# A change to a kernel

A Trainium2 kernel in Tile for eight cores. Each change is traced through the code before it is run; then its result is given, and at the end why.

## The inputs

From the reference program:

~~~python
kernel_name = 'mk_sandwich_d1_jaxref_r4_893377'
~~~

The reference program's inputs, by name, type and shape, before any split over the cores:

~~~text
L0_attn_x: bfloat16 [16, 512, 256]
L0_attn_qkv_w: bfloat16 [256, 768]
L0_attn_qkv_b: bfloat16 [768]
L0_attn_rq_w: bfloat16 [256, 64]
L0_attn_rq_b: bfloat16 [64]
L0_attn_rkv_w: bfloat16 [256, 128]
L0_attn_rkv_b: bfloat16 [128]
L0_attn_rout_w: bfloat16 [64, 256]
L0_attn_rout_b: bfloat16 [256]
L0_attn_out_w: bfloat16 [256, 256]
L0_attn_out_b: bfloat16 [256]
L0_attn_gl_w: bfloat16 [16, 1]
L0_attn_gr_w: bfloat16 [16, 1]
L0_ffn_gate_w: bfloat16 [8, 256]
L0_ffn_w_gate: bfloat16 [8, 256, 352]
L0_ffn_w_up: bfloat16 [8, 256, 352]
L0_ffn_w_down: bfloat16 [8, 352, 256]
L0_ffn_sw_gate: bfloat16 [256, 704]
L0_ffn_sw_up: bfloat16 [256, 704]
L0_ffn_sw_down: bfloat16 [704, 256]
~~~

## The kernel

This version passes the check below. Parts that the changes do not touch are left out, as marked.

~~~python
import concourse.bass as bass
import concourse.tile as tile
from concourse import mybir
BF = mybir.dt.bfloat16
F32 = mybir.dt.float32
I32 = mybir.dt.int32
U32 = mybir.dt.uint32
U16 = mybir.dt.uint16
A = mybir.AluOpType
ACT = mybir.ActivationFunctionType
X = mybir.AxisListType.X
NT = 8
EPS = 1e-5
def input_shard_spec():
    return {"L0_attn_x": (("core_a", "core_b", "hbm"), None, None)}
def kernel(tc, ins, outs):
# ... lines 17 to 25 stand in the diff
            return psA.tile([128, 512], F32, name="pA", tag="pA")
        def bankB(dt=F32):
            return psB.tile([128, 512 if dt is F32 else 1024], dt, name="pB", tag="pB")
        x = sb.tile([128, NT, 256], BF, name="x")
        xin = ins["L0_attn_x"].rearrange("b (t p) d -> p (b t) d", p=128)
# ... lines 31 to 38 left out
        brow = sb.tile([1, 768 + 64 + 128 + 256 + 32], BF, name="brow")
        O_RQ, O_RKV, O_OUT, O_GL, O_GR = 768, 832, 960, 1216, 1232
        nc.sync.dma_start(out=brow[:, 0:768], in_=ins["L0_attn_qkv_b"].rearrange("(o f) -> o f", o=1))
        nc.sync.dma_start(out=brow[:, O_RQ:O_RQ + 64], in_=ins["L0_attn_rq_b"].rearrange("(o f) -> o f", o=1))
        nc.sync.dma_start(out=brow[:, O_RKV:O_RKV + 128], in_=ins["L0_attn_rkv_b"].rearrange("(o f) -> o f", o=1))
        nc.sync.dma_start(out=brow[:, O_OUT:O_OUT + 256], in_=ins["L0_attn_out_b"].rearrange("(o f) -> o f", o=1))
        nc.sync.dma_start(out=brow[:, O_GL:O_GL + 16], in_=ins["L0_attn_gl_w"].rearrange("f o -> o f"))
        nc.sync.dma_start(out=brow[:, O_GR:O_GR + 16], in_=ins["L0_attn_gr_w"].rearrange("f o -> o f"))
# ... lines 47 to 52 left out
        wo = sb.tile([128, 2, 256], BF, name="wo")
        nc.scalar.dma_start(out=wo[:], in_=ins["L0_attn_out_w"].rearrange("(k p) f -> p k f", p=128))
# ... lines 55 to 61 left out
        wed = sb.tile([128, 8, 3, 256], BF, name="wed")
        def load_ffn():
# ... lines 64 to 66 left out
            nc.sync.dma_start(out=swd[0:64, 5], in_=ins["L0_ffn_sw_down"][640:704])
            nc.sync.dma_start(out=weg[:].rearrange("p e k f -> p (e k) f"), in_=ins["L0_ffn_w_gate"].rearrange("e (k p) f -> p (e k) f", p=128))
            nc.sync.dma_start(out=weu[:].rearrange("p e k f -> p (e k) f"), in_=ins["L0_ffn_w_up"].rearrange("e (k p) f -> p (e k) f", p=128))
            for j in range(2):
                nc.sync.dma_start(out=wed[:, :, j], in_=ins["L0_ffn_w_down"][:, 128 * j:128 * j + 128].rearrange("e p f -> p e f"))
# ... lines 72 to 78 stand in the diff
        ident = sb.tile([128, 128], BF, name="ident")
        G.affine_select(ident[:], ones[:, 0:128], pattern=[[1, 128]], compare_op=A.is_equal, fill=0.0, base=0, channel_multiplier=-1)
        identf = sb.tile([128, 128], F32, name="identf")
        G.affine_select(identf[:], onesf[:], pattern=[[1, 128]], compare_op=A.is_equal, fill=0.0, base=0, channel_multiplier=-1)
        big = sb.tile([128, 256], BF, name="big")
        V.memset(big[:], 3.0e38)
        mmask = sb.tile([128, 256], BF, name="mmask")
        G.affine_select(mmask[:, 0:128], big[:, 0:128], pattern=[[1, 128]], compare_op=A.is_gt, fill=0.0, base=0, channel_multiplier=-1)
        G.affine_select(mmask[:, 128:256], big[:, 128:256], pattern=[[-1, 128]], compare_op=A.is_ge, fill=0.0, base=0, channel_multiplier=1)
        V.memset(mmask[0:1, 128:129], 0.0)
# ... lines 89 to 95 stand in the diff
        G.affine_select(z0[:], onec[:], pattern=[[0, 1]], compare_op=A.is_equal, fill=0.0, base=0, channel_multiplier=1)
        z8 = sb.tile([128, 1], F32, name="z8")
        G.affine_select(z8[:], onec[:], pattern=[[0, 1]], compare_op=A.is_ge, fill=0.0, base=-8, channel_multiplier=1)
        pc = sb.tile([128, 16], BF, name="pc")
        V.memset(pc[:], 0.125)
        poolm = sb.tile([128, 16], BF, name="poolm")
        G.affine_select(poolm[:], pc[:], pattern=[[-8, 16]], compare_op=A.is_ge, fill=0.0, base=0, channel_multiplier=1)
        G.affine_select(poolm[:], poolm[:], pattern=[[8, 16]], compare_op=A.is_ge, fill=0.0, base=7, channel_multiplier=-1)
        mhalf = sb.tile([128, 8], F32, name="mhalf")
# ... lines 105 to 113 stand in the diff
            V.tensor_copy(bpad[:, j, :, 0:16], brow[:, j * 256:(j + 1) * 256].rearrange("p (h d) -> p h d", d=16))
        pb = bankB()
        for j in range(8):
            T.matmul(pb[:, j:j + 1], lhsT=bpad[:].rearrange("p a h d -> p (a h d)")[:, j * 128:(j + 1) * 128], rhs=ones[0:1, 0:1], start=True, stop=True)
# ... lines 118 to 130 left out
        V.tensor_copy(brp[:, 0, :, 0:16], brow[:, O_RQ:O_RQ + 64].rearrange("p (h d) -> p h d", d=16))
        V.tensor_copy(brp[:, 1, :, 0:16], brow[:, O_RKV:O_RKV + 64].rearrange("p (h d) -> p h d", d=16))
        V.tensor_copy(brp[:, 2, :, 0:16], brow[:, O_RKV + 64:O_RKV + 128].rearrange("p (h d) -> p h d", d=16))
        pb = bankB()
        for j in range(3):
            T.matmul(pb[:, j:j + 1], lhsT=brp[:, j].rearrange("p h d -> p (h d)"), rhs=ones[0:1, 0:1], start=True, stop=True)
        brqk = sb.tile([128, 3], F32, name="brqk")
        V.tensor_copy(brqk[:], pb[:, 0:3])
        pb = bankB()
        T.matmul(pb[:, 0:32], lhsT=ones[0:1, 0:128], rhs=brow[:, O_GL:O_GL + 32], start=True, stop=True)
        glr = sb.tile([128, 32], F32, name="glr")
# ... lines 142 to 148 stand in the diff
            V.tensor_copy(dst[:, :, 16], red[0:n])
            V.tensor_copy(dst[:, :, 0:16], sv)
        wve = sb.tile([128, 2, 16, 17], BF, name="wve")
        for k in range(2):
            ext(wve[:, k], wqkv[:, k, 512:768], 128, 0)
        bve = sb.tile([1, 16, 17], BF, name="bve")
        ext(bve[:], brow[:, 512:768], 1, 0)
        wroe = sb.tile([128, 16, 17], BF, name="wroe")
        ext(wroe[:], wro[:], 128, 16)
        bre = sb.tile([1, 16, 17], BF, name="bre")
        ext(bre[:], brr[:], 1, 16)
        pbt = bankB(BF)
        for k in range(2):
            T.transpose(pbt[:, k * 8:(k + 1) * 8], gw[:, k * 128:(k + 1) * 128], ident[0:8, 0:8])
        gwT = sb.tile([128, 2, 8], F32, name="gwT")
        V.tensor_copy(gwT[:].rearrange("p k e -> p (k e)"), pbt[:, 0:16])
        mv1 = sb.tile([128, NT, 2], F32, name="mv1")
        rs1 = sb.tile([128, NT], F32, name="rs1")
        xn = sb.tile([128, NT, 256], BF, name="xn", tag="xnm")
        xnT = sb.tile([128, 2, 1024], BF, name="xnT")
        qT = sb.tile([128, 4, 1024], BF, name="qT", tag="qy")
        kT = sb.tile([128, 4, 1024], BF, name="kT", tag="ky")
        vx = sb.tile([128, NT, 16, 18], BF, name="vx")
        V.memset(vx[:, :, :, 17:18], 1.0)
        rqT = sb.tile([128, 1024], BF, name="rqT")
        poolT = sb.tile([128, 2, 128], BF, name="poolT")
        rkbd = sb.tile([128, 2, 4, 64], BF, name="rkbd")
        G.memset(rkbd[:], 0.0)
        rvbd = sb.tile([128, 2, 4, 64], BF, name="rvbd")
        G.memset(rvbd[:], 0.0)
        rvo = sb.tile([128, 2, 2, 272], BF, name="rvo")
        def rstd(out, var):
            n = var.shape[-1]
            tmp = wk.tile([128, 8], F32, name="lnv", bufs=4)
            G.tensor_scalar(tmp[:, 0:n], var, EPS, None, A.add)
            G.tensor_tensor(out, tmp[:, 0:n], mhalf[:, 0:n], A.pow)
        def stage_a(b):
            for t in range(4 * b, 4 * b + 4):
                st = wk.tile([128, 6], F32, name="st", bufs=4)
# ... lines 188 to 193 left out
            pt = bankB(BF)
            pp = bankB()
            for k in range(2):
                if k:
                    pt = bankB(BF)
# ... lines 199 to 204 left out
            for g in range(4):
                for j, (wp, dst) in enumerate(((wqp, qT), (wkp, kT))):
                    pq = bankB()
                    for k in range(2):
                        T.matmul(pq[:], lhsT=wp[:, k, 4 * g:4 * g + 4].rearrange("p h d -> p (h d)"), rhs=xnT[:, k, bs], start=(k == 0), stop=(k == 1))
                    bias = bqk[:, j * 4 + g:j * 4 + g + 1]
                    if j == 0:
                        S.activation(dst[:, g, bs], pq[:], ACT.Identity, bias=bias)
                    else:
                        V.tensor_scalar(dst[:, g, bs], pq[:], bias, None, A.add)
            for i in range(4):
                t = 4 * b + i
                pv = bankB()
                for k in range(2):
                    T.matmul(pv[:, 0:272], lhsT=xnT[:, k, t * 128:(t + 1) * 128], rhs=wve[:, k].rearrange("p h d -> p (h d)"), start=(k == 0), stop=False)
                T.matmul(pv[:, 0:272], lhsT=ones[0:1, 0:128], rhs=bve[:].rearrange("p h d -> p (h d)"), start=False, stop=True)
                S.copy(vx[:, t, :, 0:17], pv[:, 0:272].rearrange("p (h d) -> p h d", d=17))
            pr = bankB()
            for k in range(2):
                T.matmul(pr[:], lhsT=wrqp[:, k].rearrange("p h d -> p (h d)"), rhs=xnT[:, k, bs], start=(k == 0), stop=(k == 1))
            V.tensor_scalar(rqT[:, bs], pr[:], brqk[:, 0:1], None, A.add)
            pr = bankB()
            for k in range(2):
                T.matmul(pr[:, 0:64], lhsT=wrkp[:, k].rearrange("p h d -> p (h d)"), rhs=poolT[:, k, b * 64:(b + 1) * 64], start=(k == 0), stop=(k == 1))
            for h in range(4):
                V.tensor_scalar(rkbd[32 * h:32 * h + 32, b, h], pr[32 * h:32 * h + 32, 0:64], brqk[32 * h:32 * h + 32, 1:2], None, A.add)
            pr = bankB()
            for k in range(2):
                T.matmul(pr[:, 0:64], lhsT=wrvp[:, k].rearrange("p h d -> p (h d)"), rhs=poolT[:, k, b * 64:(b + 1) * 64], start=(k == 0), stop=(k == 1))
            for h in range(4):
                V.tensor_scalar(rvbd[32 * h:32 * h + 32, b, h], pr[32 * h:32 * h + 32, 0:64], brqk[32 * h:32 * h + 32, 2:3], None, A.add)
            for j in range(2):
# ... lines 237 to 301 stand in the diff
                o = pv[:, h * 18:(h + 1) * 18]
                g, hh = divmod(h, 4)
                s = 8 * (g // 2) + 2 * hh + g % 2
# ... lines 305 to 376 stand in the diff
        e1024 = sb.tile([128, 8], F32, name="e1024")
        G.iota(e1024[:], pattern=[[1024, 8]], base=0, channel_multiplier=0, allow_small_or_imprecise_dtypes=True)
        thr = sb.tile([128, 8, 8], F32, name="thr")
        G.iota(thr[:], pattern=[[0, 8], [128, 8]], base=0, channel_multiplier=0, allow_small_or_imprecise_dtypes=True)
        bio = sb.tile([128, NB], F32, name="bio")
        G.iota(bio[:], pattern=[[1, NB]], base=0, channel_multiplier=0, allow_small_or_imprecise_dtypes=True)
        prow = sb.tile([128, 1], F32, name="prow")
        G.iota(prow[:], pattern=[[0, 1]], base=0, channel_multiplier=1, allow_small_or_imprecise_dtypes=True)
        for t in range(NT):
            for c in range(2):
                G.iota(xrow[:, t, c, 256:258].bitcast(U32), pattern=[[0, 1]], base=1024 * c + 128 * t, channel_multiplier=1)
        ustr = sb.tile([128, 128], BF, name="ustr")
        G.affine_select(ustr[:], ones[:, 0:128], pattern=[[1, 128]], compare_op=A.is_gt, fill=0.0, base=0, channel_multiplier=-1)
        M = sb.tile([128, NT, 8], BF, name="M")
        pos = sb.tile([128, NT, 2], U32, name="pos")
        xbuf = dram.tile([8192, 260], U16, name="xbuf")
        ybuf = dram.tile([2048, 256], BF, name="ybuf")
        scat = []
        zrow = sb.tile([128, 260], U16, name="zrow")
        V.memset(zrow[:], 0)
        nc.sync.dma_start(out=xbuf[:].rearrange("(p r) c -> p r c", p=128), in_=zrow[:].unsqueeze(1).to_broadcast([128, 64, 260]))
        def route(ts):
            n = len(ts)
            t0 = ts[0]
            tt = slice(t0, t0 + n)
            m8 = wk.tile([128, n, 8], F32, name="m8")
            i8 = wk.tile([128, n, 8], U32, name="i8")
            for j in range(n):
                V.max(m8[:, j], lgs[:, t0 + j])
                V.max_index(i8[:, j], m8[:, j], lgs[:, t0 + j])
            i8f = wk.tile([128, n, 2], F32, name="i8f")
            V.tensor_copy(i8f[:], i8[:, :, 0:2])
            M1 = wk.tile([128, n, 8], F32, name="M1")
            M2 = wk.tile([128, n, 8], F32, name="M2")
            ib = iota8[:].unsqueeze(1).to_broadcast([128, n, 8])
            V.tensor_tensor(M1[:], ib, i8f[:, :, 0:1].to_broadcast([128, n, 8]), A.is_equal)
            V.tensor_tensor(M2[:], ib, i8f[:, :, 1:2].to_broadcast([128, n, 8]), A.is_equal)
            V.tensor_tensor(M[:, tt], M1[:], M2[:], A.add)
            pr = bankB()
            for j, t in enumerate(ts):
                o = pr[:, j * 8:j * 8 + 8]
                for u in range(t):
                    T.matmul(o, lhsT=ones[:, 0:128], rhs=M[:, u], start=(u == 0), stop=False)
                T.matmul(o, lhsT=ustr[:], rhs=M[:, t], start=(t == 0), stop=True)
            R = wk.tile([128, n, 8], F32, name="R")
            V.tensor_tensor(R[:], pr[:, 0:8 * n].rearrange("p (t e) -> p t e", e=8), e1024[:].unsqueeze(1).to_broadcast([128, n, 8]), A.add)
            V.tensor_tensor(M1[:], M1[:], R[:], A.mult)
            V.tensor_tensor(M2[:], M2[:], R[:], A.mult)
            pf_ = wk.tile([128, n, 2], F32, name="posf")
            V.tensor_reduce(pf_[:, :, 0], M1[:], X, A.add)
            V.tensor_reduce(pf_[:, :, 1], M2[:], X, A.add)
            V.tensor_copy(pos[:, tt], pf_[:])
            ex = wk.tile([128, n, 8], F32, name="ex")
            V.tensor_tensor(ex[:], m8[:], m8[:, :, 0:1].to_broadcast([128, n, 8]), A.subtract)
            S.activation(ex[:], ex[:], ACT.Exp)
            zz = wk.tile([128, n], F32, name="zz")
            V.tensor_reduce(zz[:], ex[:], X, A.add)
            den = wk.tile([128, n], F32, name="den")
            V.tensor_tensor(den[:], ex[:, :, 0], ex[:, :, 1], A.add)
            V.scalar_tensor_tensor(den[:], zz[:], 1e-20, den[:], A.mult, A.add)
            V.reciprocal(den[:], den[:])
            for c in range(2):
                V.scalar_tensor_tensor(xrow[:, tt, c, 258:260].bitcast(F32).rearrange("p t o -> p (t o)"), ex[:, :, c], 2.5, den[:], A.mult, A.mult)
        def dispatch(t):
            for c in range(2):
                ins_ = G.indirect_dma_start(out=xbuf[:], out_offset=bass.IndirectOffsetOnAxis(ap=pos[:, t, c:c + 1], axis=0), in_=xrow[:, t, c], in_offset=None)
                for o in scat:
                    tc.declare_no_dep(ins_.ins, o.ins, reason="rows of different assignments are different rows")
                scat.append(ins_)
        def slow_attention():
            mask2 = wk.tile([128, 256], BF, name="mask2", bufs=1)
            zz = wk.tile([128, 256], BF, name="zz2", bufs=1)
            V.memset(zz[:], 0.0)
            G.affine_select(mask2[:, 0:128], zz[:, 0:128], pattern=[[1, 128]], compare_op=A.is_ge, fill=-3.0e38, base=0, channel_multiplier=-1)
            V.memset(mask2[:, 0:1], -3.0e38)
# ... lines 452 to 457 stand in the diff
                for h in range(16):
                    g, hh = divmod(h, 4)
# ... lines 460 to 510 stand in the diff
        badb = wk.tile([128, 1], BF, name="badb")
        V.tensor_tensor(badb[:], bad[:, 0:1], bad[:, 1:2], A.add)
        pb = bankB()
        T.matmul(pb[0:1, 0:1], lhsT=badb[:], rhs=ones[:, 0:1], start=True, stop=True)
        badi = sb.tile([1, 1], I32, name="badi")
        V.tensor_copy(badi[:], pb[0:1, 0:1])
# ... lines 517 to 524 stand in the diff
        cnt = sb.tile([128, 8], F32, name="cnt")
        V.tensor_copy(cnt[:], pc_[:, 0:8])
        g8 = wk.tile([128, 8, 8], F32, name="g8")
        V.tensor_tensor(g8[:], cnt[:].unsqueeze(2).to_broadcast([128, 8, 8]), thr[:], A.is_gt)
        nbk = wk.tile([128, 8], F32, name="nbk")
# ... lines 530 to 536 stand in the diff
        V.tensor_tensor(ge[:], ge[:], nbk[:].unsqueeze(1).to_broadcast([128, NB, 8]), A.mult)
        jb = wk.tile([128, NB], F32, name="jb")
        V.tensor_reduce(jb[:], ge[:], X, A.add)
        V.tensor_tensor(jb[:], bio[:], jb[:], A.subtract)
        V.tensor_tensor(ge[:], iota8[:].unsqueeze(1).to_broadcast([128, NB, 8]), eb[:].unsqueeze(2).to_broadcast([128, NB, 8]), A.is_equal)
        V.tensor_tensor(ge[:], ge[:], cnt[:].unsqueeze(1).to_broadcast([128, NB, 8]), A.mult)
        nr = wk.tile([128, NB], F32, name="nr")
        V.tensor_reduce(nr[:], ge[:], X, A.add)
        V.scalar_tensor_tensor(nr[:], jb[:], -128.0, nr[:], A.mult, A.add)
        oob = sb.tile([128, NB], F32, name="oob")
        V.tensor_scalar(oob[:], nr[:], prow[:], 1.0e6, A.is_le, A.mult)
# ... lines 548 to 550 left out
        V.tensor_scalar(jb[:], jb[:], 7.0, 128.0, A.min, A.mult)
        V.tensor_copy(tab[:, 0, 0:NB], eb[0:1])
        V.scalar_tensor_tensor(tab[:, 1, 0:NB], eb[0:1], 1024.0, jb[0:1], A.mult, A.add)
        ysh = sb.tile([128, NT, 256], F32, name="ysh", tag="qy")
        for b in range(2):
            bs = slice(512 * b, 512 * b + 512)
            hs = wk.tile([128, 6, 512], BF, name="hs", bufs=1)
            for f in range(6):
                n = min(128, 704 - f * 128)
                pg, pu = bankA(), bankA()
# ... lines 561 to 567 stand in the diff
                t = 4 * b + i
                po = bankB()
                for f in range(6):
                    n = min(128, 704 - f * 128)
                    T.matmul(po[:, 0:256], lhsT=hs[0:n, f, i * 128:(i + 1) * 128], rhs=swd[0:n, f], start=(f == 0), stop=(f == 5))
                S.copy(ysh[:, t], po[:, 0:256])
        _, ev = nc.values_load_multi_w_load_instructions(tab[0:1, 0, 0:NB], engines=[mybir.EngineType.PE], min_val=0, max_val=7, skip_runtime_bounds_check_because="clamped to 0..7 when the table is built")
# ... lines 575 to 603 stand in the diff
            for o in yscat:
                tc.declare_no_dep(ins_.ins, o.ins, reason="rows of different assignments are different rows")
            yscat.append(ins_)
        mine = sb.tile([128, NT, 256], BF, name="mine", tag="xnm")
        every = sb.tile([128, 8, NT, 256], BF, name="every", tag="big32")
        mv3 = sb.tile([128, NT, 2], F32, name="mv3")
        rs3 = sb.tile([128, NT], F32, name="rs3")
        y2 = sb.tile([128, 2, NT, 256], BF, name="y2", tag="ky")
        for c in range(2):
            nc.sync.dma_start(out=y2[:, c], in_=ybuf[c * 1024:(c + 1) * 1024, :].rearrange("(t p) d -> p t d", p=128))
        for t in range(NT):
            st = wk.tile([128, 6], F32, name="st", bufs=4)
            V.tensor_tensor(y2[:, 0, t], y2[:, 0, t], y2[:, 1, t], A.add)
            V.tensor_tensor(ysh[:, t], y2[:, 0, t], ysh[:, t], A.add)
            V.bn_stats(st[:], ysh[:, t])
            V.bn_aggr(mv3[:, t], st[:])
        rstd(rs3[:], mv3[:, :, 1])
        for t in range(NT):
            cc_ = wk.tile([128, 1], F32, name="cc_")
            V.scalar_tensor_tensor(cc_[:], mv3[:, t, 0:1], rs3[:, t:t + 1], c1[:, t:t + 1], A.mult, A.add)
            V.tensor_scalar(ysh[:, t], ysh[:, t], rs3[:, t:t + 1], cc_[:], A.mult, A.subtract)
            V.tensor_tensor(mine[:, t], ysh[:, t], x2[:, t], A.add)
        with tc.collective(replica_groups=[list(range(8))], shared_outs=[every[:]], sems=1) as cc:
            (recv,) = cc.sems
            cc.remote_dma_broadcast_einops(every[:].rearrange("p r t d -> p r (t d)"), mine[:].rearrange("p t d -> p (t d)"), remote_sem=recv, repeat="R p f -> S p R f")
            cc.wait_inc(recv, 16, acquire=[every[:]])
        of = outs[0].rearrange("b s d -> (b s) d")
        for r in range(8):
            nc.sync.dma_start(out=of[r * 1024:(r + 1) * 1024, :].rearrange("(t p) d -> p t d", p=128), in_=every[:, r])
~~~

## The check

Each version is built for the chip and then run in the instruction-level simulator with its race detector on. The run must end, and the outputs must be finite and agree with the reference within bounds. A version can fail by a data race, a semaphore race, a deadlock, NaN or inf, wrong values, a read of memory that it has not written, or a refusal by the build. The simulator fills memory that was never written with NaN and refuses most reads of bytes that still belong to an earlier tile. Tile gives a tile its slot at its first write; tiles of one tag take their slots in the order in which the code first writes them, while other ready work may be reordered; a deadlock over slots is found when the kernel is built.

## Change 1, to the kernel above

~~~diff
--- before.py
+++ after.py
@@ -17,9 +17,9 @@
     nc = tc.nc
     V, S, G, T = nc.vector, nc.scalar, nc.gpsimd, nc.tensor
     sb = tc.sbuf_pool(name="sb", bufs=1)
-    wk = tc.sbuf_pool(name="wk", bufs=2)
-    psA = tc.psum_pool(name="psA", bufs=3)
-    psB = tc.psum_pool(name="psB", bufs=5)
+    wk = tc.sbuf_pool(name="wk", bufs=3)
+    psA = tc.psum_pool(name="psA", bufs=4)
+    psB = tc.psum_pool(name="psB", bufs=4)
     dr = tc.tile_pool(name="dram", bufs=1, space=bass.MemoryType.DRAM)
     with sb as sb, wk as wk, psA as psA, psB as psB, dr as dram:
         def bankA():
@@ -72,7 +72,7 @@
             nc.sync.dma_start(out=wed[:, :, 2], in_=ins["L0_ffn_w_down"][:, 224:352].rearrange("e p f -> p e f"))
             G.memset(wed[0:32, :, 2], 0.0)
         load_ffn()
-        ones = sb.tile([128, 512], BF, name="ones")
+        ones = sb.tile([128, 128], BF, name="ones")
         V.memset(ones[:], 1.0)
         onesf = sb.tile([128, 128], F32, name="onesf")
         V.memset(onesf[:], 1.0)
@@ -89,7 +89,7 @@
         zf = sb.tile([128, 16], BF, name="zf")
         V.memset(zf[:], 0.0)
         lmask = sb.tile([128, 16], BF, name="lmask")
-        G.affine_select(lmask[:], zf[:], pattern=[[-8, 16]], compare_op=A.is_ge, fill=-30000.0, base=-8, channel_multiplier=1)
+        G.affine_select(lmask[:], zf[:], pattern=[[-8, 16]], compare_op=A.is_ge, fill=-1e30, base=-8, channel_multiplier=1)
         onec = sb.tile([128, 1], F32, name="onec")
         V.memset(onec[:], 1.0)
         z0 = sb.tile([128, 1], F32, name="z0")
@@ -105,9 +105,9 @@
         V.memset(mhalf[:], -0.5)
         wqp = sb.tile([128, 2, 16, 32], BF, name="wqp")
         wkp = sb.tile([128, 2, 16, 32], BF, name="wkp")
-        G.memset(wqp[:], 0.0)
-        G.memset(wkp[:], 0.0)
-        bpad = sb.tile([1, 2, 16, 32], BF, name="bpad")
+        V.memset(wqp[:], 0.0)
+        V.memset(wkp[:], 0.0)
+        bpad = wk.tile([1, 2, 16, 32], BF, name="bpad", tag="kb2", bufs=5)
         V.memset(bpad[:], 0.0)
         for j, wp in ((0, wqp), (1, wkp)):
             G.tensor_copy(wp[:, :, :, 0:16], wqkv[:, :, j * 256:(j + 1) * 256].rearrange("p k (h d) -> p k h d", d=16))
@@ -142,7 +142,7 @@
         V.tensor_copy(glr[:], pb[:, 0:32])
         def ext(dst, src, n, off):
             sv = src.rearrange("p (h d) -> p h d", d=16)
-            tmp = wk.tile([128, 16, 16], F32, name="exttmp")
+            tmp = wk.tile([128, 16, 16], F32, name="exttmp", tag="kb2", bufs=5)
             V.tensor_tensor(tmp[0:n], sv, glr[0:n, off:off + 16].unsqueeze(1).to_broadcast([n, 16, 16]), A.mult)
             red = wk.tile([128, 16], F32, name="extred")
             V.tensor_reduce(red[0:n], tmp[0:n], X, A.add)
@@ -237,65 +237,96 @@
                 pr = bankB()
                 T.matmul(pr[:, 0:272], lhsT=rvbd[:, b, 2 * j:2 * j + 2].rearrange("p h l -> p (h l)"), rhs=wroe[:].rearrange("p h d -> p (h d)"), start=True, stop=True)
                 S.copy(rvo[:, b, j], pr[:, 0:272])
-        sums = sb.tile([128, NT, 16], F32, name="sums")
+        sums = sb.tile([128, NT, 16, 2], F32, name="sums")
         x2 = sb.tile([128, NT, 256], F32, name="x2")
         c1 = sb.tile([128, NT], F32, name="c1")
         xn2T = sb.tile([128, 2, 1024], BF, name="xn2T")
         lgs = sb.tile([128, NT, 8], F32, name="lgs")
         xrow = sb.tile([128, NT, 2, 260], U16, name="xrow")
         PT = sb.tile([128, 4, 16, 256], BF, name="PT", tag="big32")
-        def latent(t):
-            b, i = divmod(t, 4)
-            nl = 16 * (i + 1)
+        amask = sb.tile([128, 2, 256], BF, name="amask")
+        G.affine_select(amask[:, 0, 0:128], zf[:, 0:1].to_broadcast([128, 128]), pattern=[[1, 128]], compare_op=A.is_gt, fill=-1e30, base=0, channel_multiplier=-1)
+        G.affine_select(amask[:, 0, 128:256], zf[:, 0:1].to_broadcast([128, 128]), pattern=[[-1, 128]], compare_op=A.is_ge, fill=-1e30, base=0, channel_multiplier=1)
+        V.memset(amask[0:1, 0, 128:129], -1e30)
+        V.tensor_copy(amask[:, 1], amask[:, 0])
+        lm2 = sb.tile([128, 2, 4, 32], BF, name="lm2")
+        V.memset(lm2[:], 0.0)
+        V.memset(lm2[:, 0, :, 16:32], -1e30)
+        V.tensor_copy(lm2[:, 0, :, 0:16], lmask[:].unsqueeze(1).to_broadcast([128, 4, 16]))
+        V.tensor_copy(lm2[:, 1, :, 16:32], lmask[:].unsqueeze(1).to_broadcast([128, 4, 16]))
+        pnz = sb.tile([128, 2, 8, 64], BF, name="pnz")
+        G.memset(pnz[:], 0.0)
+        rem3 = sb.tile([128, 2, 16, 17], BF, name="rem3")
+        def latent(p):
+            b, i0 = p // 2, 2 * (p % 2)
+            nl = 16 * (i0 + 2)
             ps = bankB()
-            psv = ps[:, 0:4 * nl].rearrange("p (h l) -> p h l", h=4)
-            T.matmul(psv, lhsT=rqT[:, t * 128:(t + 1) * 128], rhs=rkbd[:, b, :, 0:nl], start=True, stop=False)
-            T.matmul(psv[:, :, nl - 16:nl], lhsT=ident[:], rhs=lmask[:].unsqueeze(1).to_broadcast([128, 4, 16]), start=False, stop=True)
-            mx = wk.tile([128, 4], F32, name="lmx")
+            psa = ps[:, 0:8 * nl].rearrange("p (a h l) -> p a h l", a=2, h=4)
+            psv = ps[:, 0:8 * nl].rearrange("p (a l) -> p a l", a=8)
+            for a in range(2):
+                t = 2 * p + a
+                T.matmul(psa[:, a], lhsT=rqT[:, t * 128:(t + 1) * 128], rhs=rkbd[:, b, :, 0:nl], start=(a == 0), stop=False)
+            T.matmul(psv[:, :, nl - 32:nl], lhsT=ident[:], rhs=lm2[:].rearrange("p a h l -> p (a h) l"), start=False, stop=True)
+            mx = wk.tile([128, 8], F32, name="lmx")
             V.tensor_reduce(mx[:], psv, X, A.max)
-            dl = wk.tile([128, 4, 64], F32, name="ldl")
-            V.tensor_tensor(dl[:, :, 0:nl], psv, mx[:].unsqueeze(2).to_broadcast([128, 4, nl]), A.subtract)
-            pl = wk.tile([128, 4, 64], BF, name="lp")
+            dl = wk.tile([128, 8, 64], F32, name="ldl", tag="kb2", bufs=5)
+            V.tensor_tensor(dl[:, :, 0:nl], psv, mx[:].unsqueeze(2).to_broadcast([128, 8, nl]), A.subtract)
+            pl = wk.tile([128, 8, 64], BF, name="lp", tag="kb1", bufs=13)
             S.activation(pl[:, :, 0:nl], dl[:, :, 0:nl], ACT.Exp, scale=0.25)
-            sm = wk.tile([128, 4], F32, name="lsm")
+            sm = wk.tile([128, 8], F32, name="lsm")
             V.tensor_reduce(sm[:], pl[:, :, 0:nl], X, A.add)
             V.reciprocal(sm[:], sm[:])
-            if i == 0:
-                V.tensor_scalar(sm[:], sm[:], z8[:], None, A.mult)
-            pn = wk.tile([128, 4, 64], BF, name="lpn")
-            if nl < 64:
-                G.memset(pn[:, :, nl:64], 0.0)
-            V.tensor_tensor(pn[:, :, 0:nl], pl[:, :, 0:nl], sm[:].unsqueeze(2).to_broadcast([128, 4, nl]), A.mult)
+            if i0 == 0:
+                V.tensor_scalar(sm[:, 0:4], sm[:, 0:4], z8[:], None, A.mult)
+                pn = pnz[:, b]
+            else:
+                pn = wk.tile([128, 8, 64], BF, name="lpn", tag="kb1", bufs=13)[:]
+            V.tensor_tensor(pn[:, :, 0:nl], pl[:, :, 0:nl], sm[:].unsqueeze(2).to_broadcast([128, 8, nl]), A.mult)
             pt = bankB(BF)
-            for j in range(2):
+            for j in range(4):
                 T.transpose(pt[:, j * 128:(j + 1) * 128], pn[:, 2 * j:2 * j + 2].rearrange("p h l -> p (h l)"), ident[:])
-            pT = wk.tile([128, 2, 128], BF, name="lpT")
-            S.copy(pT[:].rearrange("p a q -> p (a q)"), pt[:, 0:256])
-            pr = bankB()
-            for j in range(2):
-                T.matmul(pr[:, 0:272], lhsT=pT[:, j], rhs=rvo[:, b, j], start=(j == 0), stop=False)
-            T.matmul(pr[:, 0:272], lhsT=ones[0:1, 0:128], rhs=bre[:].rearrange("p h d -> p (h d)"), start=False, stop=True)
-            return pr[:, 0:272].rearrange("p (h d) -> p h d", d=17)
+            pT = wk.tile([128, 4, 128], BF, name="lpT", tag="kb1", bufs=13)
+            S.copy(pT[:].rearrange("p a q -> p (a q)"), pt[:, 0:512])
+            rem = rem3 if p == 3 else wk.tile([128, 2, 16, 17], BF, name="rem", tag="kb1", bufs=13)
+            for a in range(2):
+                pr = bankB()
+                for j in range(2):
+                    T.matmul(pr[:, 0:272], lhsT=pT[:, 2 * a + j], rhs=rvo[:, b, j], start=(j == 0), stop=False)
+                T.matmul(pr[:, 0:272], lhsT=ones[0:1, 0:128], rhs=bre[:].rearrange("p h d -> p (h d)"), start=False, stop=True)
+                S.copy(rem[:, a].rearrange("p h d -> p (h d)"), pr[:, 0:272])
+            return rem
         def scores(t):
             b, i = divmod(t, 4)
             w = 256 if i < 3 else 128
             for gp in range(2):
                 for hh in range(4):
                     ps = bankA()
+                    psv = ps[:].rearrange("p (s q) -> p s q", s=2)
                     rows = slice(32 * hh, 32 * hh + 32)
+                    premask = hh < 2
+                    if premask:
+                        T.matmul(psv[:, :, 0:w], lhsT=ident[:], rhs=amask[:, :, 0:w], start=True, stop=False)
                     for gi in range(2):
-                        T.matmul(ps[:, gi * 256:gi * 256 + w], lhsT=kT[rows, gp * 2 + gi, t * 128:(t + 1) * 128], rhs=qT[rows, gp * 2 + gi, t * 128:t * 128 + w], start=True, stop=True)
+                        T.matmul(psv[:, gi, 0:w], lhsT=kT[rows, gp * 2 + gi, t * 128:(t + 1) * 128], rhs=qT[rows, gp * 2 + gi, t * 128:t * 128 + w], start=not premask, stop=(not premask or gi == 1))
                     so = gp * 8 + hh * 2
                     d = PT[:, t % 4, so:so + 2, 0:w]
-                    S.activation(d, ps[:].rearrange("p (s q) -> p s q", s=2)[:, :, 0:w], ACT.Exp, scale=0.25)
-                    if hh == 3 or (hh == 1 and gp == 1):
+                    S.activation(d, psv[:, :, 0:w], ACT.Exp, scale=0.25)
+                    if premask:
+                        continue
+                    if hh == 3 and gp == 1:
                         V.tensor_tensor(d, d, mmask[:, 0:w].unsqueeze(1).to_broadcast([128, 2, w]), A.min)
                     else:
                         G.affine_select(d[:, :, 0:128], d[:, :, 0:128], pattern=[[0, 2], [1, 128]], compare_op=A.is_gt, fill=0.0, base=0, channel_multiplier=-1)
                         if w == 256:
                             G.affine_select(d[:, :, 128:256], d[:, :, 128:256], pattern=[[0, 2], [-1, 128]], compare_op=A.is_ge, fill=0.0, base=0, channel_multiplier=1)
                             G.memset(d[0:1, :, 128:129], 0.0)
-        def local_pv(t):
+        def evac(t, pv, lv):
+            pvv = pv[:, 0:288].rearrange("p (h d) -> p h d", d=18)
+            S.copy(lv, pvv[:, :, 0:16])
+            V.tensor_copy(sums[:, t], pvv[:, :, 16:18])
+            if t % 4 == 0:
+                V.tensor_scalar(sums[:, t, :, 1], sums[:, t, :, 1], z0[:], None, A.add)
+        def local_pv(t, lv):
             b, i = divmod(t, 4)
             pv = bankB()
             for h in range(16):
@@ -305,72 +336,75 @@
                 if i > 0:
                     T.matmul(o, lhsT=PT[:, (t - 1) % 4, s, 128:256], rhs=vx[:, t - 1, h], start=True, stop=False)
                 T.matmul(o, lhsT=PT[:, t % 4, s, 0:128], rhs=vx[:, t, h], start=(i == 0), stop=True)
-            return pv[:, 0:288].rearrange("p (h d) -> p h d", d=18)
-        def mix(t, pv, rem, sm):
-            b, i = divmod(t, 4)
-            if i == 0:
-                V.tensor_scalar(sm, pv[:, :, 17], z0[:], None, A.add)
-            else:
-                V.tensor_copy(sm, pv[:, :, 17])
-            r = wk.tile([128, 16], F32, name="r")
-            V.reciprocal(r[:], sm)
-            z = wk.tile([128, 16], F32, name="z")
-            V.tensor_tensor(z[:], pv[:, :, 16], r[:], A.mult)
-            V.tensor_tensor(z[:], z[:], rem[:, :, 16], A.add)
-            e = wk.tile([128, 16], F32, name="e")
+            evac(t, pv, lv)
+        def mix(p, lv, rem):
+            tt = slice(2 * p, 2 * p + 2)
+            r = wk.tile([128, 2, 16], F32, name="r")
+            V.reciprocal(r[:], sums[:, tt, :, 1])
+            z = wk.tile([128, 2, 16], F32, name="z")
+            V.tensor_tensor(z[:], sums[:, tt, :, 0], r[:], A.mult)
+            V.tensor_tensor(z[:], z[:], rem[:, :, :, 16], A.add)
+            e = wk.tile([128, 2, 16], F32, name="e")
             S.activation(e[:], z[:], ACT.Exp, scale=-1.0)
-            gt = wk.tile([128, 16], F32, name="gt")
+            gt = wk.tile([128, 2, 16], F32, name="gt")
             V.tensor_scalar(gt[:], e[:], 1.0, None, A.add)
             V.reciprocal(gt[:], gt[:])
-            og = wk.tile([128, 16], F32, name="og")
+            og = wk.tile([128, 2, 16], F32, name="og")
             V.tensor_scalar(og[:], gt[:], -1.0, 1.0, A.mult, A.add)
             V.tensor_tensor(r[:], r[:], gt[:], A.mult)
-            t1 = wk.tile([128, 16, 16], BF, name="t1")
-            V.tensor_tensor(t1[:], pv[:, :, 0:16], r[:].unsqueeze(2).to_broadcast([128, 16, 16]), A.mult)
-            t2 = wk.tile([128, 16, 16], BF, name="t2")
-            V.tensor_tensor(t2[:], rem[:, :, 0:16], og[:].unsqueeze(2).to_broadcast([128, 16, 16]), A.mult)
-            mx = wk.tile([128, 256], BF, name="mixed")
-            V.tensor_tensor(mx[:], t1[:].rearrange("p h d -> p (h d)"), t2[:].rearrange("p h d -> p (h d)"), A.add)
+            t1 = wk.tile([128, 2, 16, 16], BF, name="t1", tag="kb1", bufs=13)
+            V.tensor_tensor(t1[:], lv[:], r[:].unsqueeze(3).to_broadcast([128, 2, 16, 16]), A.mult)
+            t2 = wk.tile([128, 2, 16, 16], BF, name="t2", tag="kb1", bufs=13)
+            V.tensor_tensor(t2[:], rem[:, :, :, 0:16], og[:].unsqueeze(3).to_broadcast([128, 2, 16, 16]), A.mult)
+            mx = wk.tile([128, 512], BF, name="mixed", tag="kb1", bufs=13)
+            V.tensor_tensor(mx[:], t1[:].rearrange("p a h d -> p (a h d)"), t2[:].rearrange("p a h d -> p (a h d)"), A.add)
             pt = bankB(BF)
-            for k in range(2):
+            for k in range(4):
                 T.transpose(pt[:, k * 128:(k + 1) * 128], mx[:, k * 128:(k + 1) * 128], ident[:])
-            mT = wk.tile([128, 2, 128], BF, name="mT")
-            S.copy(mT[:].rearrange("p a q -> p (a q)"), pt[:, 0:256])
+            mT = wk.tile([128, 4, 128], BF, name="mT", tag="kb1", bufs=13)
+            S.copy(mT[:].rearrange("p a q -> p (a q)"), pt[:, 0:512])
             pa = bankB()
-            for k in range(2):
-                T.matmul(pa[:, 0:256], lhsT=mT[:, k], rhs=wo[:, k], start=(k == 0), stop=False)
-            T.matmul(pa[:, 0:256], lhsT=ones[0:1, 0:128], rhs=brow[:, O_OUT:O_OUT + 256], start=False, stop=True)
+            for a in range(2):
+                o = pa[:, a * 256:(a + 1) * 256]
+                for k in range(2):
+                    T.matmul(o, lhsT=mT[:, 2 * a + k], rhs=wo[:, k], start=(k == 0), stop=False)
+                T.matmul(o, lhsT=ones[0:1, 0:128], rhs=brow[:, O_OUT:O_OUT + 256], start=False, stop=True)
             return pa
-        def norm1(t, pa):
-            st = wk.tile([128, 6], F32, name="st", bufs=4)
-            mv = wk.tile([128, 2], F32, name="mv", bufs=4)
-            V.bn_stats(st[:], pa[:, 0:256])
-            V.bn_aggr(mv[:], st[:])
-            rs = wk.tile([128, 1], F32, name="rs", bufs=4)
-            rstd(rs[:], mv[:, 1:2])
-            V.scalar_tensor_tensor(x2[:, t], pa[:, 0:256], rs[:], x[:, t], A.mult, A.add)
-            G.tensor_tensor(c1[:, t:t + 1], mv[:, 0:1], rs[:], A.mult)
-        def norm2(t):
-            st2 = wk.tile([128, 6], F32, name="st", bufs=4)
-            mv2 = wk.tile([128, 2], F32, name="mv", bufs=4)
-            V.bn_stats(st2[:], x2[:, t])
-            V.bn_aggr(mv2[:], st2[:])
-            rs2 = wk.tile([128, 1], F32, name="rs", bufs=4)
-            rstd(rs2[:], mv2[:, 1:2])
-            xf = wk.tile([128, 256], F32, name="xf")
-            V.tensor_scalar(xf[:], x2[:, t], mv2[:, 0:1], rs2[:], A.subtract, A.mult)
-            for c in range(2):
-                G.tensor_copy(xrow[:, t, c, 0:256].bitcast(BF), xf[:])
+        def stats(src, n=2):
+            st = wk.tile([128, n, 6], F32, name="st2")
+            mv = wk.tile([128, n, 2], F32, name="mv2", bufs=6)
+            for a in range(n):
+                V.bn_stats(st[:, a], src(a))
+                V.bn_aggr(mv[:, a], st[:, a])
+            rs = wk.tile([128, n], F32, name="rs2", bufs=6)
+            rstd(rs[:], mv[:, :, 1])
+            return mv, rs
+        def norms(p, pa):
+            t0 = 2 * p
+            mv, rs = stats(lambda a: pa[:, a * 256:(a + 1) * 256])
+            for a in range(2):
+                V.scalar_tensor_tensor(x2[:, t0 + a], pa[:, a * 256:(a + 1) * 256], rs[:, a:a + 1], x[:, t0 + a], A.mult, A.add)
+            G.tensor_tensor(c1[:, t0:t0 + 2], mv[:, :, 0], rs[:], A.mult)
+            mv, rs = stats(lambda a: x2[:, t0 + a])
+            xf = wk.tile([128, 2, 256], F32, name="xf", tag="kb2", bufs=5)
+            for a in range(2):
+                V.tensor_scalar(xf[:, a], x2[:, t0 + a], mv[:, a, 0:1], rs[:, a:a + 1], A.subtract, A.mult)
+                G.tensor_copy(xrow[:, t0 + a, 0, 0:256].bitcast(BF), xf[:, a])
+                V.tensor_copy(xrow[:, t0 + a, 1, 0:256], xrow[:, t0 + a, 0, 0:256])
             pf = bankB()
-            for k in range(2):
-                T.transpose(pf[:, k * 128:(k + 1) * 128], xf[:, k * 128:(k + 1) * 128], identf[:])
-            xfT = wk.tile([128, 2, 128], F32, name="xfT")
-            S.copy(xfT[:].rearrange("p a q -> p (a q)"), pf[:, 0:256])
-            V.tensor_copy(xn2T[:, :, t * 128:(t + 1) * 128], pf[:, 0:256].rearrange("p (a q) -> p a q", a=2))
+            for a in range(2):
+                for k in range(2):
+                    o = (2 * k + a) * 128
+                    T.transpose(pf[:, o:o + 128], xf[:, a, k * 128:(k + 1) * 128], identf[:])
+            xfT = wk.tile([128, 2, 256], F32, name="xfT", tag="kb2", bufs=5)
+            S.copy(xfT[:].rearrange("p a q -> p (a q)"), pf[:])
+            V.tensor_copy(xn2T[:, :, p * 256:(p + 1) * 256], pf[:].rearrange("p (a q) -> p a q", a=2))
             pl = bankB()
-            for k in range(2):
-                T.matmul(pl[:, 0:8], lhsT=xfT[:, k], rhs=gwT[:, k], start=(k == 0), stop=(k == 1))
-            V.tensor_copy(lgs[:, t], pl[:, 0:8])
+            for a in range(2):
+                for k in range(2):
+                    T.matmul(pl[:, a * 8:a * 8 + 8], lhsT=xfT[:, k, a * 128:(a + 1) * 128], rhs=gwT[:, k], start=(k == 0), stop=(k == 1))
+            V.tensor_copy(lgs[:, t0:t0 + 2].rearrange("p t e -> p (t e)"), pl[:, 0:16])
+        lv3 = sb.tile([128, 2, 16, 16], BF, name="lv3")
         NB = 23
         iota8 = sb.tile([128, 8], F32, name="iota8")
         G.iota(iota8[:], pattern=[[1, 8]], base=0, channel_multiplier=0, allow_small_or_imprecise_dtypes=True)
@@ -452,6 +486,9 @@
             G.affine_select(mask2[:, 128:256], zz[:, 128:256], pattern=[[-1, 128]], compare_op=A.is_gt, fill=-3.0e38, base=0, channel_multiplier=1)
             for t in range(NT):
                 b, i = divmod(t, 4)
+                p, a = divmod(t, 2)
+                if a == 0:
+                    lv = lv3 if p == 3 else wk.tile([128, 2, 16, 16], BF, name="lv", tag="kb1", bufs=13)
                 w = 256 if i else 128
                 lo = 0 if i else 128
                 pv = bankB()
@@ -460,51 +497,49 @@
                     rows = slice(32 * hh, 32 * hh + 32)
                     ps = bankA()
                     T.matmul(ps[:, 0:w], lhsT=qT[rows, g, t * 128:(t + 1) * 128], rhs=kT[rows, g, (t + 1) * 128 - w:(t + 1) * 128], start=True, stop=True)
-                    sc = wk.tile([128, 256], F32, name="ssc")
+                    sc = wk.tile([128, 256], F32, name="ssc", tag="kb2", bufs=5)
                     V.tensor_tensor(sc[:, 0:w], ps[:, 0:w], mask2[:, lo:256], A.add)
                     mx = wk.tile([128, 1], F32, name="smx")
                     V.tensor_reduce(mx[:], sc[:, 0:w], X, A.max)
                     V.tensor_scalar(sc[:, 0:w], sc[:, 0:w], mx[:], None, A.subtract)
-                    pe = wk.tile([128, 256], BF, name="spe")
+                    pe = wk.tile([128, 256], BF, name="spe", tag="kb1", bufs=13)
                     S.activation(pe[:, 0:w], sc[:, 0:w], ACT.Exp, scale=0.25)
                     if i == 0:
                         V.memset(pe[0:1, 0:w], 0.0)
                     pt = bankB(BF)
                     for j in range(w // 128):
                         T.transpose(pt[:, j * 128:(j + 1) * 128], pe[:, j * 128:(j + 1) * 128], ident[:])
-                    pT = wk.tile([128, 256], BF, name="spT")
+                    pT = wk.tile([128, 256], BF, name="spT", tag="kb1", bufs=13)
                     V.tensor_copy(pT[:, 0:w], pt[:, 0:w])
                     for j in range(w // 128):
                         T.matmul(pv[:, h * 18:(h + 1) * 18], lhsT=pT[:, j * 128:(j + 1) * 128], rhs=vx[:, t - w // 128 + 1 + j, h], start=(j == 0), stop=(j == w // 128 - 1))
-                sm = wk.tile([128, 16], F32, name="ssm")
-                pa = mix(t, pv[:, 0:288].rearrange("p (h d) -> p h d", d=18), latent(t), sm[:])
-                norm1(t, pa)
-                norm2(t)
-            route([0, 1, 2, 3])
-            route([4, 5, 6, 7])
+                evac(t, pv, lv[:, a])
+                if a and p < 3:
+                    norms(p, mix(p, lv, latent(p)))
+                    route([2 * p, 2 * p + 1])
+                    dispatch(2 * p)
+                    dispatch(2 * p + 1)
         stage_a(0)
-        stage_a(1)
-        rems, pas = {}, {}
-        for s in range(NT + 3):
-            t = s - 3
-            if 0 <= t:
-                norm2(t)
-            t = s - 2
-            if 0 <= t < NT:
-                norm1(t, pas.pop(t))
-            t = s - 1
-            if 0 <= t < NT:
-                pas[t] = mix(t, local_pv(t), rems.pop(t), sums[:, t])
-            if s < NT:
-                scores(s)
-                rems[s] = latent(s)
-            if s == 6:
-                route([0, 1, 2, 3])
-        route([4, 5, 6, 7])
+        rem = latent(0)
+        lvs = None
+        for s in range(NT):
+            scores(s)
+            if s == 0:
+                stage_a(1)
+            if s % 2:
+                p = s // 2
+                lv = lv3 if p == 3 else wk.tile([128, 2, 16, 16], BF, name="lv", tag="kb1", bufs=13)
+                local_pv(s - 1, lv[:, 0])
+                local_pv(s, lv[:, 1])
+                if p < 3:
+                    norms(p, mix(p, lv, rem))
+                    route([s - 1, s])
+                    dispatch(s - 1)
+                    dispatch(s)
+                    rem = latent(p + 1)
         mxs = wk.tile([128, 2], F32, name="mxs")
-        flat = sums[:].rearrange("p t h -> p (t h)")
-        V.tensor_reduce(mxs[:, 0:1], flat, X, A.max)
-        V.tensor_reduce(mxs[:, 1:2], flat, X, A.min)
+        V.tensor_reduce(mxs[:, 0:1], sums[:, :, :, 1], mybir.AxisListType.XY, A.max)
+        V.tensor_reduce(mxs[:, 1:2], sums[:, :, :, 1], mybir.AxisListType.XY, A.min)
         bad = wk.tile([128, 2], F32, name="bad")
         V.tensor_scalar(bad[:, 0:1], mxs[:, 0:1], 1e30, None, A.is_gt)
         V.tensor_scalar(bad[:, 1:2], mxs[:, 1:2], 1e-30, None, A.is_lt)
@@ -517,8 +552,10 @@
         flag = nc.values_load(badi[0:1, 0:1], min_val=0, max_val=256)
         with tc.If(flag > 0):
             slow_attention()
-        for t in range(NT):
-            dispatch(t)
+        norms(3, mix(3, lv3, rem))
+        route([6, 7])
+        dispatch(6)
+        dispatch(7)
         pc_ = bankB()
         for t in range(NT):
             T.matmul(pc_[:, 0:8], lhsT=ones[:, 0:128], rhs=M[:, t], start=(t == 0), stop=(t == NT - 1))
@@ -530,7 +567,7 @@
         V.tensor_reduce(nbk[:], g8[:], X, A.add)
         inc = wk.tile([128, 8], F32, name="inc")
         V.tensor_tensor_scan(inc[:], onesf[:, 0:8], nbk[:], 0.0, A.mult, A.add)
-        ge = wk.tile([128, NB, 8], F32, name="ge")
+        ge = wk.tile([128, NB, 8], F32, name="ge", bufs=1)
         V.tensor_tensor(ge[:], bio[:].unsqueeze(2).to_broadcast([128, NB, 8]), inc[:].unsqueeze(1).to_broadcast([128, NB, 8]), A.is_ge)
         eb = wk.tile([128, NB], F32, name="eb")
         V.tensor_reduce(eb[:], ge[:], X, A.add)
@@ -561,7 +598,7 @@
                 for w, pp in ((swg, pg), (swu, pu)):
                     for k in range(2):
                         T.matmul(pp[0:n], lhsT=w[:, k, f * 128:f * 128 + n], rhs=xn2T[:, k, bs], start=(k == 0), stop=(k == 1))
-                sg = wk.tile([128, 512], BF, name="sg")
+                sg = wk.tile([128, 512], BF, name="sg", tag="kb1", bufs=13)
                 S.activation(sg[0:n], pg[0:n], ACT.Silu)
                 V.tensor_tensor(hs[0:n, f], sg[0:n], pu[0:n], A.mult)
             for i in range(4):
@@ -575,29 +612,33 @@
         _, rv = nc.values_load_multi_w_load_instructions(tab[0:1, 1, 0:NB], engines=[mybir.EngineType.SP], min_val=0, max_val=8064, skip_runtime_bounds_check_because="expert <= 7 and block <= 7 are clamped when the table is built")
         yscat = []
         for blk in range(NB):
-            xg = wk.tile([128, 260], U16, name="xg", bufs=4)
+            xg = wk.tile([128, 260], U16, name="xg", bufs=6)
             nc.sync.dma_start(out=xg[:], in_=xbuf[bass.ds(rv[blk], 128), :])
-            di = wk.tile([128, 1], U32, name="di", bufs=4)
+            di = wk.tile([128, 1], U32, name="di", bufs=6)
             V.tensor_tensor(di[:], xg[:, 256:258].bitcast(U32), oob[:, blk:blk + 1], A.max)
             pt = bankB(BF)
             for k in range(2):
                 T.transpose(pt[:, k * 128:(k + 1) * 128], xg[:, k * 128:(k + 1) * 128].bitcast(BF), ident[:])
-            xgT = wk.tile([128, 2, 128], BF, name="xgT")
+            xgT = wk.tile([128, 2, 128], BF, name="xgT", tag="kb1", bufs=13)
             V.tensor_copy(xgT[:].rearrange("p a q -> p (a q)"), pt[:, 0:256])
             e = ev[blk]
             pg, pu = bankA(), bankA()
             for w, pp in ((weg, pg), (weu, pu)):
-                for f in range(3):
-                    fo = (0, 128, 224)[f]
-                    for k in range(2):
-                        T.matmul(pp[:, f * 128:(f + 1) * 128], lhsT=w[:, bass.ds(e, 1), k, fo:fo + 128].rearrange("p a f -> p (a f)"), rhs=xgT[:, k], start=(k == 0), stop=(k == 1))
-            sg = wk.tile([128, 384], BF, name="sge")
-            S.activation(sg[:], pg[:, 0:384], ACT.Silu)
-            hh = wk.tile([128, 3, 128], BF, name="hh")
-            V.tensor_tensor(hh[:].rearrange("p f q -> p (f q)"), sg[:], pu[:, 0:384], A.mult)
+                for k in range(2):
+                    T.matmul(pp[:, 0:352], lhsT=xgT[:, k], rhs=w[:, bass.ds(e, 1), k, :].rearrange("p a f -> p (a f)"), start=(k == 0), stop=(k == 1))
+            sg = wk.tile([128, 352], BF, name="sge", tag="kb1", bufs=13)
+            S.activation(sg[:], pg[:, 0:352], ACT.Silu)
+            hh = wk.tile([128, 352], BF, name="hh", tag="kb1", bufs=13)
+            V.tensor_tensor(hh[:], sg[:], pu[:, 0:352], A.mult)
+            ph = bankB(BF)
+            for f in range(3):
+                fo = (0, 128, 224)[f]
+                T.transpose(ph[:, f * 128:(f + 1) * 128], hh[:, fo:fo + 128], ident[:])
+            hT = wk.tile([128, 3, 128], BF, name="hT", tag="kb1", bufs=13)
+            S.copy(hT[:].rearrange("p f q -> p (f q)"), ph[:, 0:384])
             po = bankB()
             for f in range(3):
-                T.matmul(po[:, 0:256], lhsT=hh[:, f], rhs=wed[:, bass.ds(e, 1), f, :].rearrange("p a f -> p (a f)"), start=(f == 0), stop=(f == 2))
+                T.matmul(po[:, 0:256], lhsT=hT[:, f], rhs=wed[:, bass.ds(e, 1), f, :].rearrange("p a f -> p (a f)"), start=(f == 0), stop=(f == 2))
             yo = wk.tile([128, 256], BF, name="yo", bufs=4)
             S.activation(yo[:], po[:, 0:256], ACT.Copy, scale=xg[:, 258:260].bitcast(F32))
             ins_ = G.indirect_dma_start(out=ybuf[:], out_offset=bass.IndirectOffsetOnAxis(ap=di[:], axis=0), in_=yo[:], in_offset=None, bounds_check=2047, oob_is_err=False)
~~~

### Trace

1. Hunks in order.
 - Pools: `wk` default 2→3, `psA` 3→4, `psB` 5→4. `ones` becomes [128,128]. `lmask` fill becomes -1e30.
 - Two memsets move to V. `bpad` and `exttmp` join tag `kb2` (5 slots).
 - `sums` gains a last axis of 2. New: `amask`, `lm2`, `pnz`, `rem3`, `lv3`.
 - `latent`, `mix` and the norms work on pairs of tiles. `scores` masks hh 0 and 1 through PSUM. `evac` is new.
 - `slow_attention` now routes and dispatches for p<3. The main loop is rebuilt; pair 3 runs after the If.
 - Many temporaries move to `kb1` (13 slots). The expert loop swaps its matmul operands and adds a transpose.

2. Banks: 4+4=8 tiles of 2 KiB, exactly PSUM. Does any code hold more than 4 `pB` tiles? The slow path holds `pv` across a head's `pt`: two. `stage_a` holds `pp` with successive `pt`. `mix` hands `pa` to `norms`, where the statistics and `x2` consume it before `pf`'s group. The expert loop uses `pt`, `ph`, `po` in sequence. FFN holds `pg, pu`, 2 of 4 in psA. No printed site keeps four live.

3. `kb1`: the largest tile is `rem`, 2*16*17*2=1088 bytes; 13 make 14144. `kb2`: the largest is 2048; 5 make 10240. The old separate doubles of these names add up to about 25600, so the merge is neutral. Additions are a few KiB, partly repaid by `ones`, `bpad` and `ge`. The total cannot be formed, since allocations stand in left-out lines.

4. Slot cycles in `kb1`: in the main loop `rem` lives from `latent(p)` to `mix(p)`, `lv` from `local_pv` to `mix`. Between them come `lp`, `lpn`, `lpT`, `t1`, `t2`, `mixed`, `mT`, each consumed by the next step. About nine are named per pair, two of them long-lived. For p=3, `rem3` and `lv3` lie in `sb`, so nothing in a rotating tag crosses the If. Thirteen slots cannot close a cycle here.

5. `ones` shrinks: is a column past 127 read? Printed uses are `ones[:, 0:128]`, `ones[0:1, 0:128]`, `ones[0:1, 0:1]` and `ones[:, 0:1]`. Left-out lines could hold others; no guess.

6. `latent(0)`: b=0, i0=0, nl=32, 256 columns. a=0 has start=True on columns 0-127; a=1 has start=False on 128-255. Does a=1 add to stale data? The Trainium skill's PSUM page says a first matmul's flag clears the bits of the whole 2 KiB bank on its quadrants, and a later one overwrites where bits are clear. All 128 partitions are written, so a=1 overwrites. The `lm2` matmul then finds bits set on all 256 columns and adds. For p=1, nl=64, 512 columns: one bank.

7. Mask content: for a=0 the last 32 latents are [lmask, -1e30]; for a=1, [0, lmask]. Tile 2p has its own 16 latents at nl-32..nl-17, tile 2p+1 at nl-16..nl-1. They match. Rows p<8 of tile 0 are wholly masked: score plus -1e30 rounds to one constant, the difference is 0, exp is 1, the sum 32, and `z8` zeroes `sm[:, 0:4]`. No inf and no 0/0. Elsewhere exp(-2.5e29) is 0. Identity zeros times -1e30 stay zero.

8. `pnz[:, b]` serves p=0 and p=2; columns 32-63 stay at `G.memset(pnz[:], 0.0)`. For p=1 and 3 nl=64 fills all of `lpn`. So the transposes read only written bytes. Transpose j holds head pair j%2 of a=j//2, and `pT[:, 2 * a + j]` meets `rvo[:, b, j]`.

9. `scores`, hh<2: the mask matmul starts over both halves, gi=0 and gi=1 add, and gi=1 stops. Does a later start erase anything? `start=not premask` is False there. The mask contracts 128 rows, the scores 32; could two row tiles collide in a bank? The PSUM page's collision concerns different row tiles of one tiling mode, and the TensorE page says MATMULs start and complete in program order. The full-array mask shares the score's row group. `amask` repeats the old conditions: q>k, then k>=q, with row 0 column 128 masked. For i=3, w=128 and only `PT[..., 0:128]` is written; `local_pv` reads 128:256 only for i>0 from t-1, whose i<3.

10. Loop trips. s=0: scores(0), stage_a(1). s=1: `local_pv(0)` and `(1)` read PT slots 0 and 1; then mix(0), route([0,1]), latent(1). s=4 overwrites slot 0, last read by t=1 at s=1. s=7: `lv3` is filled, no mix. `latent(3)` ran at s=5, so `rem` is `rem3`.

11. `evac`: columns 16:18 go to `sums[:, t]`: 0 is the gate term, 1 the denominator. t=0 and 4 add `z0`, before the reciprocal. The XY reduction covers [128,8,16], all written by s=7. ScalarE and VectorE both read `pv`; Tile serializes two engines on one bank.

12. `mix`/`norms`: `pa` holds two groups; a=1's start clears bits only after a=0 has finished, and data stay. `pf` offset (2k+a)*128 yields (k, a q), the layout `xfT[:, k, a*128:...]` and `xn2T[:, :, p*256:...]` read. `rstd` sees n=2. The u16 copy of `xrow` is exact, below 2^24. `x2` and `lgs` cover pairs 0-2 in the loop and 3 afterwards.

13. Routing in pairs: `route` for t sums `M[:, u]` for u<t, all written by earlier pairs or earlier in the same call, so positions match the former ones. Scatters follow `pos` and `xrow` through tracked accesses; the `xbuf` zero fill precedes them and is not in `scat`.

14. Does a repeated dispatch in the If race? `scat` waives ordering between a fast scatter of pair 1 and a slow one of pair 0, which may share a row. Per pair, rewriting `pos` waits for the earlier scatter's read; across pairs nothing printed does. It executes only if a denominator is above 1e30 or below 1e-30. Ordinary drawn inputs should not reach this; the drawing code is not shown.

15. Experts: `pp[:, 0:352]` = token × feature, K=128, N=352, within 512. `hh` is [token, 352]; transposes at 0, 128, 224 give blocks, and the overlap 224-255 meets `wed[0:32, :, 2]` = 0. `hT[:, f]` is [feature, token], as the old `hh` was. The transposes are even-count unit-step bf16, so each element lands in place.

16. Precision: `lv` and `rem` add one bf16 rounding before products already stored in bf16. A flipped expert choice is possible but unlikely to break the bounds.

17. Weighing: no certain fault stands. The riskiest access is `latent`'s second matmul without start into a shared bank, closed by `start=(a == 0)` over all quadrants. Left over are the space total, the unseen uses of `ones` and the dormant scatter race in the If. The forecast is a pass.

Verdict before the run: it passes the check (chance of passing: 77 in 100).

### Result

The version passed the check.

## Why change 1 passed

A near version deadlocked:

~~~text
concourse.bass_interp.DeadlockException: Deadlock detected!
Tile spe_1751 (needed by I-1731, BassTileConditionalBlock from kernel.py::552) is waiting for a slot of tag 'kb1' of pool 'wk' (bufs=14); only 1 of that tag's slots is held (by rem_1538), but this control-flow block can't start until as many are free as its body uses.
If the tiles on a line above must be live at the same time, raise bufs= for their tag or give some of them another tag.
Core 0, ins I-4274, InstReciprocal from kernel.py::342 deadlocked waiting for instruction I-4272, InstTensorCopy from kernel.py::325 to complete in instruction I-4274
[cut]
~~~

From that version to this one (the hunks that bear on the fault; 12 others are left out):

~~~diff
--- before.py
+++ after.py
@@ -257,4 +257,5 @@
         pnz = sb.tile([128, 2, 8, 64], BF, name="pnz")
         G.memset(pnz[:], 0.0)
+        rem3 = sb.tile([128, 2, 16, 17], BF, name="rem3")
         def latent(p):
             b, i0 = p // 2, 2 * (p % 2)
@@ -280,12 +281,12 @@
                 pn = pnz[:, b]
             else:
-                pn = wk.tile([128, 8, 64], BF, name="lpn", tag="kb1", bufs=14)[:]
+                pn = wk.tile([128, 8, 64], BF, name="lpn", tag="kb1", bufs=13)[:]
             V.tensor_tensor(pn[:, :, 0:nl], pl[:, :, 0:nl], sm[:].unsqueeze(2).to_broadcast([128, 8, nl]), A.mult)
             pt = bankB(BF)
             for j in range(4):
                 T.transpose(pt[:, j * 128:(j + 1) * 128], pn[:, 2 * j:2 * j + 2].rearrange("p h l -> p (h l)"), ident[:])
-            pT = wk.tile([128, 4, 128], BF, name="lpT", tag="kb1", bufs=14)
+            pT = wk.tile([128, 4, 128], BF, name="lpT", tag="kb1", bufs=13)
             S.copy(pT[:].rearrange("p a q -> p (a q)"), pt[:, 0:512])
-            rem = wk.tile([128, 2, 16, 17], BF, name="rem", tag="kb1", bufs=14)
+            rem = rem3 if p == 3 else wk.tile([128, 2, 16, 17], BF, name="rem", tag="kb1", bufs=13)
             for a in range(2):
                 pr = bankB()
~~~

The weak place is the conditional block `with tc.If(flag > 0): slow_attention()`. Its body draws tiles from `kb1` (`lv`, `spe`, `spT` and those of `mix` and `latent`). The near version's message states the rule: the block "can't start until as many are free as its body uses".

There `latent` took `rem` from `kb1` for every p. The last one, `latent(3)`, called at s=5, is read only by `norms(3, mix(3, lv3, rem))`, which stands after the If. So `rem_1538` holds a slot until an instruction behind the block has run, while the block waits for that slot: a cycle. The message says one slot of 14 is held, so the body needed all 14 (inferred from the message).

`rem = rem3 if p == 3 else wk.tile(...)` breaks it: `rem3` is in `sb`, outside the tag. `lv3` does the same for `lv`, and the near version's message names no `lv` among the holders. The other `rem` tiles are read by `mix` for p<3, before the If, and can be released.

The cut from 14 to 13 slots does not loosen the wait; the 12 hunks left out are not shown here.

On a chip. No chip run of this version is shown, and a pass in the simulator leaves that open.

The trace in hindsight. Step 4 decided it: "nothing in a rotating tag crosses the If" names the protection, though not the rule that a block needs its slots free at its start.

Step 3's count holds. The old doubles, two slots each, of the names merged into `kb1` and `kb2` come to 25600 bytes by the printed shapes (`exttmp` through `sge` and `hh`), against 14144+10240=24384: a saving of 1216, so "neutral" is close.

Steps 3 and 5 left space and unseen uses of `ones` open; the pass settles the build's space and that no use of `ones` was refused. Step 14's waived order inside the If is in the passing version; whether the run took that branch is not shown. Step 16's rounding stayed within bounds.

To carry over. When temporaries move into one rotating tag that a conditional block's body also uses, list every tile of that tag written before the block and read after it; each holds a slot the block may wait for.
